# A change to a kernel

A Trainium2 kernel in raw Bass. Each change is traced through the code before it is run; then its result is given, and at the end why.

## The inputs

From the reference program:

~~~python
kernel_name = 'mk_perceiver_d1_seqx_r4_e59c96'
~~~

The reference program's inputs, by name, type and shape:

~~~text
x: float32 [2, 256, 256]
ctx_1024: float32 [2, 4096, 256]
itok_BxS_0_255: int32 [2, 256]
L0_xattn_Wqkv: float32 [4, 768, 256]
L0_xattn_bqkv: float32 [4, 768]
L0_xattn_Wo: float32 [4, 256, 256]
L0_xattn_bo: float32 [4, 256]
L0_xattn_Wq_c: float32 [4, 256, 256]
L0_xattn_Wkv_c: float32 [4, 512, 256]
L0_xattn_Wo_c: float32 [4, 256, 256]
L0_xattn_Wg: float32 [4, 1024, 256]
L0_xattn_Wu: float32 [4, 1024, 256]
L0_xattn_Wd: float32 [4, 256, 1024]
L0_xattn_n1: float32 [4, 256]
L0_xattn_n2: float32 [4, 256]
L0_xattn_n3: float32 [4, 256]
L0_xattn_nf: float32 [256]
L0_attn_wq: float32 [256, 256]
L0_attn_wkv: float32 [512, 256]
L0_attn_wo: float32 [256, 256]
L0_attn_gamma: float32 [256]
L0_attn_beta: float32 [256]
L0_ffn_w_gate: float32 [1024, 256]
L0_ffn_w_up: float32 [1024, 256]
L0_ffn_w_down: float32 [256, 1024]
~~~

## The kernel

This version passes the check below. Parts that the changes do not touch are left out, as marked.

~~~python
from contextlib import ExitStack
import concourse.bass as bass
from concourse import mybir
F32 = mybir.dt.float32
BF16 = mybir.dt.bfloat16
I32 = mybir.dt.int32
ALU = mybir.AluOpType
ACT = mybir.ActivationFunctionType
AX_X = mybir.AxisListType.X
P = 128
B, L, D = 2, 256, 256
H, HD = 16, 16
NL = 4
S_CTX = 4096
LOOKBACK = 128
F = 1024
QT = L // P
KT = D // P
HT = H // KT
FT = F // P
# ... lines 21 to 24 left out
MAGIC = 12582912.0
# ... lines 26 to 29 left out
C_ID, C_CAUSAL, C_HEAD, C_COS, C_SIN, C_IOTA, C_BAND, C_CORNER = 0, 128, 384, 392, 424, 456, 584, 712
# ... lines 31 to 33 left out
NSELF, NCROSS = len(SELF), len(CROSS)
GROUPS = [(0, b, *g) for b in range(B) for g in SELF] + [(1, b, *g) for b in range(B) for g in CROSS]
NG = len(GROUPS)
S0, S1, C0, C1 = 0, NSELF, B * NSELF, B * NSELF + NCROSS
WINDOW = [(blk, k, half) for blk in range(QT) for k in range(KT) for half in range(2)] + [("corner", 0, 0)]
NORMS = 3 * B
SBANKS, PBANKS, DBANKS = 3, 2, 2
LAYER_USES = (
    [u for b in range(B) for u in (f"n0{b}", f"qk{b}0", f"qk{b}1", f"v{b}", f"tq{b}0", f"tq{b}1")]
    + [u for b in range(B) for u in (f"oT{b}", f"wo{b}", f"n1{b}", f"kv{b}", f"qc{b}0", f"qc{b}1")]
# ... lines 44 to 57 stand in the diff
        at[u] = (n % DBANKS, seen[n % DBANKS])
        seen[n % DBANKS] += 1
    return at, seen
LAYER_AT, LAYER_TOTAL = bank_order(LAYER_USES)
TAIL_AT, _ = bank_order(TAIL_USES)
def perceiver(nc, x_in, ctx_in, seg_in, wa_in, wb_in, wc_in, nrm_in, bias_in, vec_in, wt_in, wf_in, const_in, out):
    stack = ExitStack()
    with stack:
        def sb(name, shape, dt=F32):
            return stack.enter_context(nc.sbuf_tensor(name, shape, dt))
        def ps(name):
            return stack.enter_context(nc.psum_tensor(name, [P, 512], F32))
        def sem(name):
            return stack.enter_context(nc.semaphore(name))
        X0 = sb("X0", [P, 4, D])
        X = sb("X", [P, 4, D])
        hs = sb("hs", [P, 4, D])
        hT = [sb(f"hT{b}", [P, KT, L]) for b in range(B)]
        WAB = sb("WAB", [P, WA_N + WB_N])
# ... lines 77 to 79 left out
        bias = sb("bias", [P, 4 * D])
        vec = sb("vec", [P, 3 * D])
        WT = sb("WT", [P, KT * 4 * D])
# ... lines 83 to 85 left out
        HID = [sb(f"HID{b}", [P, 2 * QT * 2 * D]) for b in range(B)]
        QK = [HID[b][:, 0:QT * 2 * D].rearrange("p (t n) -> p t n", t=QT) for b in range(B)]
        QR = [HID[b][:, QT * 2 * D:].rearrange("p (t n) -> p t n", t=QT) for b in range(B)]
        AT = [HID[b][:, :].rearrange("p (f n) -> p f n", f=FT) for b in range(B)]
        V = [sb(f"V{b}", [P, QT, D]) for b in range(B)]
        QM = [sb(f"QM{b}", [P, KT, HT, L]) for b in range(B)]
        kTs = [sb(f"kTs{b}", [P, KT, L]) for b in range(B)]
        Pr = sb("Pr", [P, 3, 512])
        PT = sb("PT", [P, 3, 512])
        ON = sb("ON", [P, B * QT * D])
        On = [ON[:, b * QT * D:(b + 1) * QT * D].rearrange("p (t n) -> p t n", t=QT) for b in range(B)]
        RT = ON[:, :].rearrange("p (t n) -> p t n", t=QT)
        oT = [sb(f"oT{b}", [P, KT, L]) for b in range(B)]
# ... lines 99 to 104 left out
        SG = sb("SG", [P, 2, L])
# ... lines 106 to 132 left out
        maskB = sb("maskB", [P, 4, P], BF16)
        maskG = sb("maskG", [P, QT, P], BF16)
        bst = sb("bst", [P, 8, QT, 6])
        mv = sb("mv", [P, 8, QT, 2])
# ... lines 137 to 143 stand in the diff
        WQ = WAB[:, 0:3 * 1024].bitcast(BF16).rearrange("p (w n) -> p w n", w=3)
        xq = mA[:, :, :].rearrange("p t n -> p (t n)").bitcast(BF16).rearrange("p (t n) -> p t n", t=4)
        xqT = [mB[:, 2 * b:2 * b + 2, :].rearrange("p t n -> p (t n)").bitcast(BF16)
               .rearrange("p (k n) -> p k n", k=KT) for b in range(B)]
        am = sb("am", [P, 4, 4])
        am2 = sb("am2", [P, 4, 4])
        sgu = sb("sgu", [P, 4, 3])
        psS = [ps(f"psS{i}") for i in range(SBANKS)]
        psP = [ps(f"psP{i}") for i in range(PBANKS)]
        psO = ps("psO")
        psD = [ps(f"psD{i}") for i in range(DBANKS)]
        c_ld, x_ld, seg_ld, vec_ld = sem("c_ld"), sem("x_ld"), sem("seg_ld"), sem("vec_ld")
        wa_ld, wb_ld, wc_ld, nrm_ld, bias_ld = sem("wa_ld"), sem("wb_ld"), sem("wc_ld"), sem("nrm_ld"), sem("bias_ld")
        wt_ld, wf_ld, ct_ld, g_ct_ld = sem("wt_ld"), sem("wf_ld"), sem("ct_ld"), sem("g_ct_ld")
        d_full = [sem(f"d_full{i}") for i in range(DBANKS)]
        d_free = [sem(f"d_free{i}") for i in range(DBANKS)]
        consts_set = sem("consts_set")
        nb_set = sem("nb_set")
        few_done = sem("few_done")
        x_first = sem("x_first")
        ss_set, ms_set, rstd_set, h_set = (sem(n) for n in ("ss_set", "ms_set", "rstd_set", "h_set"))
        cos_set, sin_set, qr_set = (sem(n) for n in ("cos_set", "sin_set", "qr_set"))
        xbo_set = sem("xbo_set")
        s_full, s_max, s_exp, t_full, t_copied, pv_done = (
            sem(n) for n in ("s_full", "s_max", "s_exp", "t_full", "t_copied", "pv_done"))
        rl_set, on_set = sem("rl_set"), sem("on_set")
        mask_cmp, mask_set = sem("mask_cmp"), sem("mask_set")
        or_copied, crl_set, con_set = sem("or_copied"), sem("crl_set"), sem("con_set")
        gu_full, hid_set, y_full, y_free = sem("gu_full"), sem("hid_set"), sem("y_full"), sem("y_free")
        g_rel, g_cmp, g_mask, g_kv_full, g_kv_set = (
            sem(n) for n in ("g_rel", "g_cmp", "g_mask", "g_kv_full", "g_kv_set"))
        g_s_full, g_bmax, g_max, g_exp, g_t_full, g_t_copied, g_pv_done = (
            sem(n) for n in ("g_s_full", "g_bmax", "g_max", "g_exp", "g_t_full", "g_t_copied", "g_pv_done"))
        g_dm, g_nmr, g_al, g_lr, g_scaled, g_added = (
            sem(n) for n in ("g_dm", "g_nmr", "g_al", "g_lr", "g_scaled", "g_added"))
        sg_set = sem("sg_set")
        ln_var, ln_rstd = sem("ln_var"), sem("ln_rstd")
        v_step = sem("v_step")
# ... lines 182 to 187 stand in the diff
        stored = sem("stored")
        ident = const[:, C_ID:C_ID + P]
        headmask = const[:, C_HEAD:C_HEAD + HT]
        cos = const[:, C_COS:C_COS + QT * HD].rearrange("p (t d) -> p t d", t=QT)
# ... lines 192 to 194 left out
        corner = const[:, C_CORNER:C_CORNER + HD]
# ... lines 196 to 203 left out
        Wt = WT[:, :].rearrange("p (w k n) -> p w k n", w=4, k=KT)
        def filled(l, use):
            k, n = (LAYER_AT if use in LAYER_AT else TAIL_AT)[use]
            return d_full[k], l * LAYER_TOTAL[k] + n + 1
        def free_for(l, use):
            k, n = (LAYER_AT if use in LAYER_AT else TAIL_AT)[use]
            return d_free[k], l * LAYER_TOTAL[k] + n + 1
        def emptied(l, use):
            k, n = (LAYER_AT if use in LAYER_AT else TAIL_AT)[use]
            return d_free[k], l * LAYER_TOTAL[k] + n + 2
        def bank(use):
            return psD[(LAYER_AT if use in LAYER_AT else TAIL_AT)[use][0]]
        def full(use):
            return d_full[(LAYER_AT if use in LAYER_AT else TAIL_AT)[use][0]]
        def free(use):
            return d_free[(LAYER_AT if use in LAYER_AT else TAIL_AT)[use][0]]
        def heads(ap):
            return ap.rearrange("p t (h d) -> p (t h) d", d=HD)
        def tiles(ap):
            return ap.rearrange("p (a n) -> p a n", a=2)
        def GU(t):
            return QM[t // 2][:, :, :, :].rearrange("p k h n -> p (k h n)")[:, (t % 2) * 2048:(t % 2) * 2048 + F]
        def GR(t):
            return QM[t // 2][:, :, :, :].rearrange("p k h n -> p (k h n)")[:, (t % 2) * 2048 + F:(t % 2) * 2048 + 2 * F]
        def GQ(t):
            return AT[t // 2][:, :, :].rearrange("p f n -> p (f n)").bitcast(BF16)[:, (t % 2) * 2048:(t % 2) * 2048 + F]
        def GQT(t):
            return AT[t // 2][:, :, :].rearrange("p f n -> p (f n)").bitcast(BF16)[:, (t % 2) * 2048 + F:(t % 2) * 2048 + 2 * F]
# ... lines 232 to 275 left out
        def _(pe):
# ... lines 277 to 371 left out
            def out_T(l, b, use, src, ready, value):
                pe.wait_ge(ready, value)
                transposes(l, use, src, b)
            def out_proj(l, b, use, W, source):
                pe.wait_ge(*emptied(l, source))
                pe.wait_ge(*free_for(l, use))
                for t in range(QT):
                    mm = project(l, use, t * D, lambda k: oT[b][:, k, t * P:(t + 1) * P], lambda k: W[:, k, :])
                mm.then_inc(full(use), 1)
# ... lines 381 to 508 left out
            with pe.Fori(0, NL - 1) as l:
# ... lines 510 to 521 left out
                        qkv(l + 1, 0, 2)
                for k in range(KT):
                    rotated_T(l + 1, 0, k)
# ... lines 525 to 544 stand in the diff
                mm.then_inc(full(f"wk{b}"), 1)
                pe.wait_ge(*free_for(NL, f"wv{b}"))
# ... lines 547 to 559 stand in the diff
                    pe.wait_ge(sig_set, i - SBANKS + 1)
                S = psS[i % SBANKS]
                if blk == "corner":
                    for k in range(KT):
                        mm = pe.matmul(S[:, k * P:(k + 1) * P].rearrange("p (h q) -> p h q", h=HT), kTs[b][:, k, 0:P],
                                       QM[b][:, k, :, P:P + HD], start=(k == 0), stop=True, skip_group_check=True)
                else:
                    mm = pe.matmul(S[:, :].rearrange("p (h q) -> p h q", h=4), kTs[b][:, k, blk * P:(blk + 1) * P],
# ... lines 568 to 578 stand in the diff
                    for h in range(H):
                        mm = pe.matmul(psO[0:HD, D + h * HD:D + (h + 1) * HD], T[:, h * HD:(h + 1) * HD],
                                       V[b][:, 0, h * HD:(h + 1) * HD], start=False, stop=True, skip_group_check=True)
                else:
# ... lines 583 to 601 stand in the diff
                    for t in range(QT):
# ... lines 603 to 634 stand in the diff
                act.wait_ge(ready, value)
                for t in range(QT):
                    a = nc.scalar.activation(hs[:, 2 * b + t, :], X[:, 2 * b + t, :], ACT.Square,
                                             accum_out=ss[:, i * B + b, t:t + 1])
                a.then_inc(ss_set, 1)
            def masked_q(src, b, k, heads_of=range(HT)):
                for h in heads_of:
                    a = nc.scalar.activation(QM[b][:, k, h, :], src, ACT.Copy, scale=headmask[:, h:h + 1])
                return a
            def self_qk(l, b, half):
                use = f"tq{b}1"
                if half == 0:
                    act.wait_ge(*filled(l, use))
                    nc.scalar.activation(kTs[b][:, 1, :], bank(use)[:, L:2 * L], ACT.Copy)
                    masked_q(bank(use)[:, 0:L], b, 1, range(HT // 2))
                else:
                    masked_q(bank(use)[:, 0:L], b, 1, range(HT // 2, HT)).then_inc(free(use), 1)
            def exp(l, i):
# ... lines 653 to 657 left out
                for j in range(nh):
                    s = q * H + h0 + j
                    a = nc.scalar.activation(Pr[:, i % 3, j * keys:(j + 1) * keys],
                                             psS[i % SBANKS][:, j * keys:(j + 1) * keys], ACT.Exp,
                                             bias=nm[:, b, s:s + 1], accum_out=total[:, b, s:s + 1])
                a.then_inc(s_exp, 1)
            def copy_oT(l, b, use):
                act.wait_ge(*filled(l, use))
                a = nc.scalar.activation(oT[b][:, :, :].rearrange("p k n -> p (k n)"), bank(use)[:, :], ACT.Copy)
                a.then_inc(free(use), 1)
            def cross_qm(l, b, half):
                use = f"qc{b}1"
                if half == 0:
                    act.wait_ge(*filled(l, use))
                    masked_q(bank(use)[:, 0:L], b, 1, range(HT // 2))
                else:
                    masked_q(bank(use)[:, 0:L], b, 1, range(HT // 2, HT)).then_inc(free(use), 1)
# ... lines 675 to 678 left out
            def further_blocks(l, b, nx):
                with act.If(nx > 0):
                    with act.Fori(0, nx) as j:
                        c = act.snap((l * B + b) * nx + j)
                        for i, (q, h0, nh, keys) in enumerate(CROSS):
# ... lines 684 to 686 left out
                            for m in range(nh):
                                s = q * H + h0 + m
                                a = nc.scalar.activation(Pr[:, i % 3, m * P:(m + 1) * P],
                                                         psS[2 * (i % 2)][:, m * P:(m + 1) * P], ACT.Exp,
                                                         bias=nmN[:, b, s:s + 1], accum_out=lB[:, b, s:s + 1])
# ... lines 692 to 695 left out
            def gate(l, b, f):
                n = b * FT + f
                act.wait_ge(gu_full, l * B * FT + n + 1)
# ... lines 699 to 705 stand in the diff
                    S1 + 1: lambda: copy_oT(l, 0, "oT0"), S1 + 3: lambda: squares(1, 0, *emptied(l, "wo0")),
                    S1 + 7: lambda: cross_qm(l, 0, 0), S1 + 8: lambda: cross_qm(l, 0, 1),
                    C0 + 1: lambda: copy_oT(l, 1, "oT1"), C0 + 3: lambda: squares(1, 1, *emptied(l, "wo1")),
                    C0 + 7: lambda: (cross_qm(l, 1, 0), cross_qm(l, 1, 1)),
                    C1 + 2: lambda: copy_oT(l, 0, "coT0"), C1 + 4: lambda: squares(2, 0, *emptied(l, "cwo0")),
                }
                for first, end in ((S0, C1), (C1, NG)):
# ... lines 713 to 721 stand in the diff
                    if f == 1:
                        copy_oT(l, 1, "coT1")
                    if f == 3:
                        squares(2, 1, *emptied(l, "cwo1"))
# ... lines 726 to 732 left out
            with act.Fori(0, NL - 1) as l:
                attention(l, nx)
                hidden_0(l)
                for f in range(FT):
                    gate(l, 1, f)
                    if f == 0:
# ... lines 739 to 786 stand in the diff
            def done(ins):
                steps[0] += 1
                ins.then_inc(v_step, 1)
                dve.wait_ge(v_step, steps[0])
            def mean_square(l, i, b):
                dve.wait_ge(ss_set, l * NORMS + i * B + b + 1)
                dve.tensor_scalar(ms[:, i * B + b, :], ss[:, i * B + b, :], 1.0 / D, RMS_EPS, ALU.mult, ALU.add)\
                   .then_inc(ms_set, 1)
# ... lines 795 to 800 left out
            def weigh_T(l, i, b):
                use = f"n{i}{b}"
                dve.wait_ge(nrm_ld, l * 16 + 16)
                dve.wait_ge(*filled(l, use))
# ... lines 805 to 807 left out
                v.then_inc(free(use), 1)
            def biased_qkv(l, b, part):
                if part == 0:
                    dve.wait_ge(bias_ld, l * 16 + 16)
                if part < QT:
                    use = f"qk{b}{part}"
                    dve.wait_ge(*filled(l, use))
# ... lines 815 to 831 left out
            def masked_q(src, b, n=HT, h0=0):
                return dve.tensor_tensor(QM[b][:, 0, h0:h0 + n, :], src.unsqueeze(1).broadcast_to([P, n, L]),
                                         headmask[:, h0:h0 + n].unsqueeze(2).broadcast_to([P, n, L]), ALU.mult)
# ... lines 835 to 867 left out
            def down_residual(l, b):
                dve.wait_ge(y_full, l * B + b + 1)
                x = X[:, 2 * b:2 * b + 2, :]
                dve.tensor_tensor(x, x, tiles(psO[:, :]), ALU.add).then_inc(y_free, 1)
            def cross_qm(l, b, half):
                use = f"qc{b}0"
                if half == 0:
                    dve.wait_ge(*filled(l, use))
                    masked_q(bank(use)[:, 0:L], b, HT // 2)
                else:
                    masked_q(bank(use)[:, 0:L], b, HT // 2, HT // 2).then_inc(free(use), 1)
# ... lines 879 to 921 left out
            def hidden(l, b, f):
                n = b * FT + f
                dve.wait_ge(sg_set, l * B * FT + n + 1)
                dve.tensor_tensor(AT[b][:, f, :], SG[:, n % 2, :], psS[(GU_FIRST + n) % SBANKS][:, L:2 * L], ALU.mult)\
                   .then_inc(hid_set, 1)
            def layernorm(n, b, src, dst, last):
# ... lines 928 to 933 left out
                dve.tensor_scalar(lve[:, n, :], mv[:, n, :, 1], LN_EPS, None, ALU.add).then_inc(ln_var, 1)
# ... lines 935 to 939 left out
            def quantise_scales(t, n, src, which):
                a = (am, am2)[which]
                done(dve.tensor_reduce(a[:, t:t + n, 0], src, AX_X, ALU.max, apply_absolute_value=True))
                done(dve.tensor_scalar(a[:, t:t + n, 1], a[:, t:t + n, 0], 1e-5, None, ALU.max))
                done(dve.reciprocal(a[:, t:t + n, 2], a[:, t:t + n, 1]))
                dve.tensor_scalar(a[:, t:t + n, 3], a[:, t:t + n, 1], 1.0 / 127.0, None, ALU.mult)
                done(dve.tensor_scalar(a[:, t:t + n, 2], a[:, t:t + n, 2], 127.0, None, ALU.mult))
            def round_tile(src, t, which, dst, done_set):
                a = (am, am2)[which]
                done(dve.tensor_scalar(src, src, a[:, t, 2:3], MAGIC, ALU.mult, ALU.add))
                done(dve.tensor_scalar(src, src, MAGIC, 127.0, ALU.subtract, ALU.min))
                dve.tensor_scalar(dst, src, -128.0, None, ALU.max).then_inc(done_set, 1)
            def attention(l, nx):
                between = {
# ... lines 954 to 958 left out
                    S1 + 2: lambda: (dve.wait_ge(xbo_set, l * B + 1), residual(l, 0, "wo0")),
                    S1 + 4: lambda: mean_square(l, 1, 0), S1 + 5: lambda: normalise(l, 1, 0),
                    S1 + 6: lambda: (weigh_T(l, 1, 0), cross_kv(l, 0)),
                    S1 + 7: lambda: cross_qm(l, 0, 0), S1 + 8: lambda: cross_qm(l, 0, 1),
                    C0: lambda: self_out(l, 1),
# ... lines 964 to 970 stand in the diff
                }
                for first, end in ((S0, C1), (C1, NG)):
                    max_(l, first)
# ... lines 974 to 994 left out
            dve.sem_inc(y_free, 1)
            dve.sem_inc(g_kv_full, 1)
            dve.wait_ge(x_ld, 16)
            layernorm(0, 0, X0, X, lambda v: v.then_inc(x_first, 1))
            mean_square(0, 0, 0)
            layernorm(1, 1, X0, X, lambda v: v.then_inc(x_first, 1))
# ... lines 1001 to 1021 left out
            dve.tensor_tensor(maskB[:, :, :], mA[:, :, :], mB[:, :, :], ALU.add).then_inc(mask_set, 1)
# ... lines 1023 to 1027 left out
            with dve.Fori(0, NL - 1) as l:
# ... lines 1029 to 1045 left out
                add_sines(l + 1, 0)
                hidden(l, 1, 7)
                for half in range(2):
                    self_qk(l + 1, 0, half)
# ... lines 1050 to 1063 stand in the diff
                                                 vec[:, 0:D], ALU.mult, ALU.mult)
# ... lines 1065 to 1091 stand in the diff
                n = m.shape[1]
# ... lines 1093 to 1145 stand in the diff
            def rsqrt(l, i, b):
                pool.wait_ge(ms_set, l * NORMS + i * B + b + 1)
                nc.gpsimd.tensor_tensor(rstd[:, i * B + b, :], ms[:, i * B + b, :], mhalf[:, :], ALU.pow)\
                    .then_inc(rstd_set, 1)
            def ln_rsqrt(n):
                pool.wait_ge(ln_var, n + 1)
                nc.gpsimd.tensor_tensor(lrs[:, n, :], lve[:, n, :], mhalf[:, :], ALU.pow).then_inc(ln_rstd, 1)
            def sines(l, b, first=False):
                for t in range(QT):
                    pool.wait_ge(*emptied(l, f"qk{b}{t}"))
                if not first:
                    pool.wait_ge(qr_set, l * B + b)
                    if b == 0:
                        pool.wait_ge(*filled(l - 1, "coT1"))
# ... lines 1160 to 1172 left out
            def further_blocks(l, b, nx):
                with pool.If(nx > 0):
                    nc.gpsimd.tensor_tensor(segR[:, :], segF[:, :], step[:, :], ALU.subtract).then_inc(g_rel, 1)
                    pool.wait_ge(g_rel, 2 * (l * B + b) * (nx + 1) + 1)
                    nc.gpsimd.tensor_tensor(segL[:, :], segR[:, :], look[:, :], ALU.subtract).then_inc(g_rel, 1)
                    with pool.Fori(0, nx) as j:
# ... lines 1179 to 1188 left out
                        nc.gpsimd.tensor_tensor(lR[:, b, :], lR[:, b, :], al[:, b, :], ALU.mult).then_inc(g_lr, 1)
# ... lines 1190 to 1196 left out
            def attention(l, nx):
                rsqrt(l, 0, 1)
                add_bo(l, 1)
                sines(l, 1)
                rsqrt(l, 1, 0)
                rsqrt(l, 1, 1)
                further_blocks(l, 0, nx)
                rsqrt(l, 2, 0)
                further_blocks(l, 1, nx)
                rsqrt(l, 2, 1)
            pool.wait_ge(pool_set, 1)
# ... lines 1208 to 1215 left out
            pool.wait_ge(consts_set, 2)
            with pool.Fori(0, NL - 1) as l:
                attention(l, nx)
                rsqrt(l + 1, 0, 0)
# ... lines 1220 to 1238 stand in the diff
def constants():
    import numpy as np
    c = np.zeros((P, C_N), np.float32)
    p = np.arange(P)
# ... lines 1243 to 1264 left out
def kernel(**inputs):
# ... lines 1266 to 1269 left out
    X, A, G = "L0_xattn_", "L0_attn_", "L0_ffn_"
# ... lines 1271 to 1278 left out
    bias = np.concatenate([a[X + "bqkv"], a[X + "bo"]], -1)
    vec = np.concatenate([a[X + "nf"], a[A + "gamma"], a[A + "beta"]])[None, :]
# ... lines 1281 to 1292 left out
~~~

## The check

Each version is built for the chip and then run in the instruction-level simulator with its race detector on. The run must end, and the outputs must be finite and agree with the reference within bounds. A version can fail by a data race, a semaphore race, a deadlock, NaN or inf, wrong values, a read of memory that it has not written, or a refusal by the build. The simulator fills memory that was never written with NaN and refuses most reads of bytes that still belong to an earlier tile.

## Change 1, to the kernel above

~~~diff
--- before.py
+++ after.py
@@ -44,14 +44,14 @@
     + [u for b in range(B) for u in (f"coT{b}", f"cwo{b}", f"n2{b}")]
 )
 TAIL_USES = (
-    [u for b in range(B) for u in (f"an{b}", f"wq0{b}", f"wq1{b}", f"wk{b}", f"wv{b}")] + ["sum"]
-    + [u for b in range(B) for u in (f"moT{b}", f"mwo{b}")]
-    + [u for b in range(B) for u in (f"fn{b}",)]
-    + [f"{w}{t}{j}" for t in range(2 * B) for j in range(2) for w in "gu"]
-    + [u for t in range(2 * B) for u in (f"gT{t}", f"d{t}")]
+    ["sum"] + [u for b in range(B) for u in (f"an{b}", f"wq0{b}", f"wq1{b}", f"wk{b}", f"wv{b}")]
+    + ["moT0", "mwo0", "fn0", "moT1", "mwo1", "gT0", "d0", "fn1"] + [u for t in range(1, 4) for u in (f"gT{t}", f"d{t}")]
 )
 KV_BANK = ("qc11", "n20")
 GU_FIRST = (NG - 2) % 3
+NW = len(WINDOW)
+ABS_CHUNKS = 4
+ABS_AT = [1, 2, 3, 4, 5, 6, 7, 10, S1 + 5, S1 + 9, S1 + 10, S1 + 11]
 def bank_order(uses):
     seen, at = [0] * DBANKS, {}
     for n, u in enumerate(uses):
@@ -137,7 +137,9 @@
         lve = sb("lve", [P, 8, QT])
         lrs = sb("lrs", [P, 8, QT])
         ones = sb("ones", [P, P])
-        asum = sb("asum", [P, 3])
+        asum = sb("asum", [P, 3 * ABS_CHUNKS])
+        awsum = sb("awsum", [P, 3])
+        negmagic = sb("negmagic", [P, 1])
         WF = sb("WF", [P, 3, 2048])
         mw = sb("mw", [P, 3])
         rw = sb("rw", [P, 3])
@@ -182,6 +184,8 @@
         an_set = sem("an_set")
         ws_full, sig_set, tau_set, wpv_done = sem("ws_full"), sem("sig_set"), sem("tau_set"), sem("wpv_done")
         mo_set = sem("mo_set")
+        qg_full, qg_free, qu_full, qu_free = sem("qg_full"), sem("qg_free"), sem("qu_full"), sem("qu_free")
+        gq_scale_set, gq_scaled, gq_clamped = sem("gq_scale_set"), sem("gq_scaled"), sem("gq_clamped")
         asum_set, mw_set, tern_set, sgu_set = sem("asum_set"), sem("mw_set"), sem("tern_set"), sem("sgu_set")
         pool_set, tern_step = sem("pool_set"), sem("tern_step")
         xq_set, gq_set = sem("xq_set"), sem("gq_set")
@@ -525,20 +529,17 @@
                 down(l, 1)
             attention(NL - 1, nx)
             hidden_0(NL - 1)
-            for f in range(FT):
-                gate_up(NL - 1, 1, f)
-                if f == 0:
-                    down(NL - 1, 0)
-            down(NL - 1, 1)
-            pe.wait_ge(wt_ld, 16)
-            for b in range(B):
+            def window_T(b):
                 pe.wait_ge(an_set, b + 1)
                 transposes(NL, f"an{b}", hs[:, 2 * b:2 * b + 2, :], b)
+            def window_q(b):
+                pe.wait_ge(wt_ld, 16)
                 pe.wait_ge(*emptied(NL, f"an{b}"))
                 for m in range(KT):
                     pe.wait_ge(*free_for(NL, f"wq{m}{b}"))
                     project(NL, f"wq{m}{b}", 0, lambda k: Wt[:, 0, k, m * P:(m + 1) * P],
                             lambda k: hT[b][:, k, :]).then_inc(full(f"wq{m}{b}"), 1)
+            def window_kv(b):
                 pe.wait_ge(*free_for(NL, f"wk{b}"))
                 for m in range(KT):
                     mm = project(NL, f"wk{b}", m * L, lambda k: Wt[:, 1, k, m * P:(m + 1) * P], lambda k: hT[b][:, k, :])
@@ -547,13 +548,9 @@
                 for t in range(QT):
                     mm = project(NL, f"wv{b}", t * D, lambda k: hT[b][:, k, t * P:(t + 1) * P], lambda k: Wt[:, 2, k, :])
                 mm.then_inc(full(f"wv{b}"), 1)
-            pe.wait_ge(asum_set, 3)
-            pe.wait_ge(pool_set, 1)
-            pe.wait_ge(*free_for(NL, "sum"))
-            pe.matmul(bank("sum")[:, 0:3], ones[:, :], asum[:, :], start=True, stop=True).then_inc(full("sum"), 1)
             def window_scores(i):
-                b, (blk, k, half) = i // 9, WINDOW[i % 9]
-                if i % 9 == 0:
+                b, (blk, k, half) = i // NW, WINDOW[i % NW]
+                if i % NW == 0:
                     for use in (f"wq0{b}", f"wq1{b}", f"wk{b}"):
                         pe.wait_ge(*emptied(NL, use))
                 if i >= SBANKS:
@@ -568,11 +565,13 @@
                                    QM[b][:, k, 4 * half:4 * half + 4, blk * P:(blk + 1) * P], start=True, stop=True)
                 mm.then_inc(ws_full, 1)
             def window_pv(i):
-                b, (blk, k, half) = i // 9, WINDOW[i % 9]
-                if i % 9 == 0:
+                b, (blk, k, half) = i // NW, WINDOW[i % NW]
+                if i % NW == 0:
                     pe.wait_ge(*emptied(NL, f"wv{b}"))
                     if b:
                         pe.wait_ge(mo_set, b)
+                    else:
+                        pe.wait_ge(y_free, NL * B + 1)
                 pe.wait_ge(tau_set, i + 1)
                 T = PT[:, i % 3, :]
                 if blk == "corner":
@@ -583,19 +582,10 @@
                     for j in range(4):
                         h = k * HT + 4 * half + j
                         mm = pe.matmul(psO[:, blk * D + h * HD:blk * D + (h + 1) * HD], T[:, j * P:(j + 1) * P],
-                                       V[b][:, blk, h * HD:(h + 1) * HD], start=(i % 9 == 0 and j == 0), stop=True,
+                                       V[b][:, blk, h * HD:(h + 1) * HD], start=(i % NW == 0 and j == 0), stop=True,
                                        skip_group_check=True)
                 mm.then_inc(wpv_done, 1)
-            window_scores(0)
-            window_scores(1)
-            for i in range(18):
-                if i + 2 < 18:
-                    window_scores(i + 2)
-                window_pv(i)
-            for b in range(B):
-                out_T(NL, b, f"moT{b}", On[b], mo_set, b + 1)
-                out_proj(NL, b, f"mwo{b}", Wt[:, 3, :, :], f"moT{b}")
-            for b in range(B):
+            def rounded_T(b):
                 pe.wait_ge(xq_set, 2 * b + 2)
                 pe.wait_ge(*free_for(NL, f"fn{b}"))
                 for k in range(KT):
@@ -603,32 +593,70 @@
                         mm = pe.transpose(bank(f"fn{b}")[:, :].bitcast(BF16)[:, k * L + t * P:k * L + (t + 1) * P],
                                           xq[:, 2 * b + t, k * P:(k + 1) * P], identB[:, :])
                 mm.then_inc(full(f"fn{b}"), 1)
-            pe.wait_ge(tern_set, 3)
-            for t in range(4):
-                pe.wait_ge(*emptied(NL, f"fn{t // 2}"))
+            def quantised_gate_up(t):
+                if t == 0:
+                    pe.wait_ge(tern_set, 2)
+                if t % 2 == 0:
+                    pe.wait_ge(*emptied(NL, f"fn{t // 2}"))
                 for j in range(2):
-                    for w in range(2):
-                        use = f"{'gu'[w]}{t}{j}"
-                        pe.wait_ge(*free_for(NL, use))
+                    for w, (ready, used) in enumerate(((qg_full, qg_free), (qu_full, qu_free))):
+                        if 2 * t + j:
+                            pe.wait_ge(used, 2 * t + j)
                         Wx = WQ[:, w, :].rearrange("p (k n) -> p k n", k=KT)
                         for k in range(KT):
-                            mm = pe.matmul(bank(use)[:, :], xqT[t // 2][:, k, (t % 2) * P:(t % 2 + 1) * P],
+                            mm = pe.matmul(psP[w][:, :], xqT[t // 2][:, k, (t % 2) * P:(t % 2 + 1) * P],
                                            Wx[:, k, j * 512:(j + 1) * 512], start=(k == 0), stop=(k == KT - 1))
-                        mm.then_inc(full(use), 1)
-            WDq = WQ[:, 2, :].rearrange("p (f n) -> p f n", f=FT)
-            for t in range(4):
+                        mm.then_inc(ready, 1)
+            def quantised_down(t):
                 pe.wait_ge(gq_set, t + 1)
                 pe.wait_ge(*free_for(NL, f"gT{t}"))
                 for f in range(FT):
                     mm = pe.transpose(bank(f"gT{t}")[:, :].bitcast(BF16)[:, f * P:(f + 1) * P],
                                       GQ(t)[:, f * P:(f + 1) * P], identB[:, :])
                 mm.then_inc(full(f"gT{t}"), 1)
+                pe.wait_ge(tern_set, 3)
                 pe.wait_ge(*emptied(NL, f"gT{t}"))
                 pe.wait_ge(*free_for(NL, f"d{t}"))
                 for f in range(FT):
-                    mm = pe.matmul(bank(f"d{t}")[:, 0:D], GQT(t)[:, f * P:(f + 1) * P], WDq[:, f, :],
-                                   start=(f == 0), stop=(f == FT - 1))
+                    mm = pe.matmul(bank(f"d{t}")[:, 0:D], GQT(t)[:, f * P:(f + 1) * P],
+                                   WQ[:, 2, f * D:(f + 1) * D], start=(f == 0), stop=(f == FT - 1))
                 mm.then_inc(full(f"d{t}"), 1)
+            pe.wait_ge(asum_set, 3 * ABS_CHUNKS)
+            pe.wait_ge(pool_set, 1)
+            pe.wait_ge(*free_for(NL, "sum"))
+            pe.matmul(bank("sum")[:, 0:3 * ABS_CHUNKS], ones[:, :], asum[:, :], start=True, stop=True)\
+              .then_inc(full("sum"), 1)
+            for f in range(FT):
+                gate_up(NL - 1, 1, f)
+                if f == 0:
+                    down(NL - 1, 0)
+                if f == 5:
+                    window_T(0)
+                if f == 6:
+                    window_q(0)
+            window_kv(0)
+            down(NL - 1, 1)
+            between = {4: lambda: window_T(1), 6: lambda: window_q(1), 7: lambda: window_kv(1),
+                       NW + 1: lambda: out_T(NL, 0, "moT0", On[0], mo_set, 1),
+                       NW + 2: lambda: out_proj(NL, 0, "mwo0", Wt[:, 3, :, :], "moT0"),
+                       NW + 8: lambda: rounded_T(0)}
+            window_scores(0)
+            window_scores(1)
+            for i in range(2 * NW):
+                if i + 2 < 2 * NW:
+                    window_scores(i + 2)
+                between.get(i, lambda: None)()
+                window_pv(i)
+            quantised_gate_up(0)
+            out_T(NL, 1, "moT1", On[1], mo_set, 2)
+            out_proj(NL, 1, "mwo1", Wt[:, 3, :, :], "moT1")
+            quantised_gate_up(1)
+            quantised_down(0)
+            rounded_T(1)
+            for t in range(1, 4):
+                if t < 3:
+                    quantised_gate_up(t + 1)
+                quantised_down(t)
         @block.scalar
         def _(act):
             def squares(i, b, ready, value):
@@ -699,7 +727,7 @@
                 if n >= 2:
                     act.wait_ge(hid_set, l * B * FT + n - 1)
                 nc.scalar.activation(SG[:, n % 2, :], psS[(GU_FIRST + n) % SBANKS][:, 0:L], ACT.Silu).then_inc(sg_set, 1)
-            def attention(l, nx):
+            def attention(l, nx, last=False):
                 between = {
                     0: lambda: squares(0, 1, y_free, l * B + 1),
                     8: lambda: self_qk(l, 1, 0), 9: lambda: self_qk(l, 1, 1),
@@ -713,9 +741,19 @@
                     for i in range(first, end):
                         exp(l, i)
                         between.get(i, lambda: None)()
+                        if last and i in ABS_AT:
+                            sum_abs(ABS_AT.index(i))
                     b = int(first == C1)
                     cross_outputs(l, b)
                     further_blocks(l, b, nx)
+            def sum_abs(n):
+                if n == 0:
+                    act.wait_ge(wf_ld, 16)
+                else:
+                    act.wait_ge(asum_set, n)
+                w, at = n // ABS_CHUNKS, n % ABS_CHUNKS * 512
+                nc.scalar.activation(SG[:, :, :].rearrange("p a n -> p (a n)"), WF[:, w, at:at + 512],
+                                     ACT.Abs, accum_out=asum[:, n:n + 1]).then_inc(asum_set, 1)
             def hidden_0(l):
                 for f in range(FT):
                     gate(l, 0, f)
@@ -739,48 +777,61 @@
                         squares(0, 0, y_free, l * B + 2)
                 for half in range(2):
                     self_qk(l + 1, 0, half)
-            attention(NL - 1, nx)
+            attention(NL - 1, nx, last=True)
             hidden_0(NL - 1)
+            def window_qm(b):
+                act.wait_ge(*filled(NL, f"wq1{b}"))
+                masked_q(bank(f"wq1{b}")[:, 0:L], b, 1).then_inc(free(f"wq1{b}"), 1)
+            def window_v(b):
+                act.wait_ge(*filled(NL, f"wv{b}"))
+                nc.scalar.activation(V[b][:, :, :].rearrange("p t n -> p (t n)"), bank(f"wv{b}")[:, :], ACT.Copy)\
+                  .then_inc(free(f"wv{b}"), 1)
+            def ternary(w):
+                act.wait_ge(tern_step, w + 1)
+                nc.scalar.activation(WQ[:, w, :], WF[:, w, :], ACT.Sign, bias=negmagic[:, :]).then_inc(tern_set, 1)
+            def quantised_gates(t):
+                act.wait_ge(sgu_set, t // 2 * 2 + 2)
+                for j in range(2):
+                    act.wait_ge(qg_full, 2 * t + j + 1)
+                    nc.scalar.activation(GR(t)[:, j * 512:(j + 1) * 512], psP[0][:, :], ACT.Silu,
+                                         scale=sgu[:, t, 0:1]).then_inc(qg_free, 1)
+            def scale_hidden(t):
+                act.wait_ge(gq_scale_set, t + 1)
+                nc.scalar.activation(GU(t), GU(t), ACT.Copy, scale=am2[:, t, 2:3], bias=MAGIC).then_inc(gq_scaled, 1)
+            def unbias_hidden(t):
+                act.wait_ge(gq_clamped, t + 1)
+                nc.scalar.activation(GQ(t), GU(t), ACT.Copy, bias=-MAGIC).then_inc(gq_set, 1)
+            def copy_hidden_T(t):
+                act.wait_ge(*filled(NL, f"gT{t}"))
+                nc.scalar.activation(GQT(t), bank(f"gT{t}")[:, :].bitcast(BF16), ACT.Copy).then_inc(free(f"gT{t}"), 1)
             for f in range(FT):
                 gate(NL - 1, 1, f)
                 if f == 0:
                     squares(0, 0, y_free, (NL - 1) * B + 2)
-            squares(0, 1, y_free, (NL - 1) * B + 3)
-            act.wait_ge(wf_ld, 16)
-            for w in range(3):
-                if w:
-                    act.wait_ge(asum_set, w)
-                nc.scalar.activation(AT[0][:, :, :].rearrange("p f n -> p (f n)"), WF[:, w, :],
-                                     ACT.Abs, accum_out=asum[:, w:w + 1]).then_inc(asum_set, 1)
-            for b in range(B):
-                act.wait_ge(*filled(NL, f"wq1{b}"))
-                a = masked_q(bank(f"wq1{b}")[:, 0:L], b, 1)
-                a.then_inc(free(f"wq1{b}"), 1)
-                act.wait_ge(*filled(NL, f"wv{b}"))
-                a = nc.scalar.activation(V[b][:, :, :].rearrange("p t n -> p (t n)"), bank(f"wv{b}")[:, :], ACT.Copy)
-                a.then_inc(free(f"wv{b}"), 1)
-            for i in range(18):
-                n = 2 * P if WINDOW[i % 9][0] == "corner" else 512
+            window_qm(0)
+            window_v(0)
+            squares(0, 1, y_free, NL * B + 1)
+            between = {1: lambda: ternary(0), 3: lambda: ternary(1), 5: lambda: ternary(2),
+                       6: lambda: window_qm(1), 7: lambda: window_v(1), NW + 1: lambda: copy_oT(NL, 0, "moT0")}
+            for i in range(2 * NW):
+                n = 2 * P if WINDOW[i % NW][0] == "corner" else 512
                 act.wait_ge(ws_full, i + 1)
                 if i >= 3:
                     act.wait_ge(tau_set, i - 2)
                 nc.scalar.activation(Pr[:, i % 3, 0:n], psS[i % SBANKS][:, 0:n], ACT.Sigmoid).then_inc(sig_set, 1)
-            for b in range(B):
-                act.wait_ge(*filled(NL, f"moT{b}"))
-                a = nc.scalar.activation(oT[b][:, :, :].rearrange("p k n -> p (k n)"), bank(f"moT{b}")[:, :], ACT.Copy)
-                a.then_inc(free(f"moT{b}"), 1)
-            for t in range(4):
-                act.wait_ge(sgu_set, 2)
-                for j in range(2):
-                    use = f"g{t}{j}"
-                    act.wait_ge(*filled(NL, use))
-                    a = nc.scalar.activation(GR(t)[:, j * 512:(j + 1) * 512], bank(use)[:, :], ACT.Silu,
-                                             scale=sgu[:, t, 0:1])
-                    a.then_inc(free(use), 1)
-            for t in range(4):
-                act.wait_ge(*filled(NL, f"gT{t}"))
-                a = nc.scalar.activation(GQT(t), bank(f"gT{t}")[:, :].bitcast(BF16), ACT.Copy)
-                a.then_inc(free(f"gT{t}"), 1)
+                between.get(i, lambda: None)()
+            quantised_gates(0)
+            copy_oT(NL, 1, "moT1")
+            scale_hidden(0)
+            quantised_gates(1)
+            unbias_hidden(0)
+            copy_hidden_T(0)
+            for t in range(1, 4):
+                scale_hidden(t)
+                if t < 3:
+                    quantised_gates(t + 1)
+                unbias_hidden(t)
+                copy_hidden_T(t)
         @block.vector
         def _(dve):
             steps = [0]
@@ -964,7 +1015,7 @@
                     C0 + 2: lambda: (dve.wait_ge(xbo_set, l * B + 2), residual(l, 1, "wo1")),
                     C0 + 3: lambda: (mean_square(l, 1, 1), normalise(l, 1, 1)),
                     C0 + 4: lambda: weigh_T(l, 1, 1), C0 + 5: lambda: cross_kv(l, 1),
-                    C0 + 6: lambda: (cross_qm(l, 1, 0), cross_qm(l, 1, 1)),
+                    C0 + 6: lambda: cross_qm(l, 1, 0), C0 + 7: lambda: cross_qm(l, 1, 1),
                     C1: lambda: cross_out(l, 0), C1 + 3: lambda: residual(l, 0, "cwo0"),
                     C1 + 4: lambda: (mean_square(l, 2, 0), normalise(l, 2, 0)),
                     C1 + 5: lambda: weigh_T(l, 2, 0),
@@ -1050,14 +1101,7 @@
                 down_residual(l, 1)
             attention(NL - 1, nx)
             hidden_0(NL - 1)
-            for f in range(FT):
-                hidden(NL - 1, 1, f)
-                if f == 0:
-                    down_residual(NL - 1, 0)
-            down_residual(NL - 1, 1)
-            dve.wait_ge(vec_ld, 16)
-            for b in range(B):
-                mean_square(NL, 0, b)
+            def final_norm(b):
                 dve.wait_ge(rstd_set, NL * NORMS + b + 1)
                 for t in range(QT):
                     v = dve.scalar_tensor_tensor(hs[:, 2 * b + t, :], X[:, 2 * b + t, :], rstd[:, b, t:t + 1],
@@ -1065,27 +1109,95 @@
                 done(v)
                 x = X0[:, 2 * b:2 * b + 2, :]
                 done(dve.tensor_tensor(x, x, hs[:, 2 * b:2 * b + 2, :], ALU.add))
-                layernorm(2 + b, b, X0, hs, lambda v: v.then_inc(an_set, 1))
-            for b in range(B):
+            def window_T(b):
                 dve.wait_ge(*filled(NL, f"an{b}"))
-                v = dve.tensor_copy(hT[b][:, :, :].rearrange("p k n -> p (k n)"), bank(f"an{b}")[:, :])
-                v.then_inc(free(f"an{b}"), 1)
+                dve.tensor_copy(hT[b][:, :, :].rearrange("p k n -> p (k n)"), bank(f"an{b}")[:, :])\
+                   .then_inc(free(f"an{b}"), 1)
+            def window_qm(b):
                 dve.wait_ge(*filled(NL, f"wq0{b}"))
-                v = masked_q(bank(f"wq0{b}")[:, 0:L], b)
-                v.then_inc(free(f"wq0{b}"), 1)
+                masked_q(bank(f"wq0{b}")[:, 0:L], b).then_inc(free(f"wq0{b}"), 1)
+            def window_k(b):
                 dve.wait_ge(*filled(NL, f"wk{b}"))
-                v = dve.tensor_copy(kTs[b][:, :, :].rearrange("p k n -> p (k n)"), bank(f"wk{b}")[:, :])
-                v.then_inc(free(f"wk{b}"), 1)
+                dve.tensor_copy(kTs[b][:, :, :].rearrange("p k n -> p (k n)"), bank(f"wk{b}")[:, :])\
+                   .then_inc(free(f"wk{b}"), 1)
+            def window_out(b):
+                dve.wait_ge(wpv_done, (b + 1) * NW)
+                dve.tensor_copy(On[b][:, :, :].rearrange("p t n -> p (t n)"), psO[:, :]).then_inc(mo_set, 1)
+            def window_norm(b):
+                dve.wait_ge(*filled(NL, f"mwo{b}"))
+                dve.tensor_tensor(X[:, 2 * b:2 * b + 2, :], hs[:, 2 * b:2 * b + 2, :], tiles(bank(f"mwo{b}")[:, :]), ALU.add)\
+                   .then_inc(free(f"mwo{b}"), 1)
+                dve.wait_ge(*emptied(NL, f"mwo{b}"))
+                layernorm(4 + 2 * b, b, X, hs, done)
+            def window_residual(b):
+                x, z = X0[:, 2 * b:2 * b + 2, :], hs[:, 2 * b:2 * b + 2, :]
+                done(dve.tensor_tensor(z, z, vec[:, D:2 * D].unsqueeze(1).broadcast_to([P, QT, D]), ALU.mult))
+                done(dve.tensor_tensor(z, z, vec[:, 2 * D:3 * D].unsqueeze(1).broadcast_to([P, QT, D]), ALU.add))
+                done(dve.tensor_tensor(x, x, z, ALU.add))
+            def round_tokens(b):
+                quantise_scales(b * 2, 2, hs[:, 2 * b:2 * b + 2, :], 0)
+                for w in range(2):
+                    dve.tensor_scalar(sgu[:, 2 * b:2 * b + 2, w], am[:, 2 * b:2 * b + 2, 3], mw[:, w:w + 1], None, ALU.mult)\
+                       .then_inc(sgu_set, 1)
+                ts = (2 * b, 2 * b + 1)
+                for t in ts:
+                    v = dve.tensor_scalar(hs[:, t, :], hs[:, t, :], am[:, t, 2:3], MAGIC, ALU.mult, ALU.add)
+                done(v)
+                for t in ts:
+                    v = dve.tensor_scalar(hs[:, t, :], hs[:, t, :], MAGIC, 127.0, ALU.subtract, ALU.min)
+                done(v)
+                for t in ts:
+                    dve.tensor_scalar(xq[:, t, :], hs[:, t, :], -128.0, None, ALU.max).then_inc(xq_set, 1)
+            def rounded_T(b):
+                dve.wait_ge(*filled(NL, f"fn{b}"))
+                dve.tensor_copy(xqT[b][:, :, :].rearrange("p k n -> p (k n)"),
+                                bank(f"fn{b}")[:, :].bitcast(BF16)[:, 0:KT * L]).then_inc(free(f"fn{b}"), 1)
+            def quantised_hidden(t):
+                dve.wait_ge(sgu_set, t // 2 * 2 + 2)
+                for j in range(2):
+                    dve.wait_ge(qu_full, 2 * t + j + 1)
+                    dve.wait_ge(qg_free, 2 * t + j + 1)
+                    dve.scalar_tensor_tensor(GU(t)[:, j * 512:(j + 1) * 512], psP[1][:, :],
+                                             sgu[:, t, 1:2], GR(t)[:, j * 512:(j + 1) * 512], ALU.mult, ALU.mult)\
+                       .then_inc(qu_free, 1)
+            def hidden_scales(t):
+                dve.wait_ge(qu_free, 2 * t + 2)
+                quantise_scales(t, 1, GU(t).unsqueeze(1), 1)
+                dve.tensor_scalar(sgu[:, t, 2:3], am2[:, t, 3:4], mw[:, 2:3], None, ALU.mult).then_inc(gq_scale_set, 1)
+            def clamp_hidden(t):
+                dve.wait_ge(gq_scaled, t + 1)
+                dve.tensor_scalar(GU(t), GU(t), MAGIC + 127.0, MAGIC - 128.0, ALU.min, ALU.max).then_inc(gq_clamped, 1)
+            def output(t):
+                dve.wait_ge(gq_scale_set, t + 1)
+                dve.wait_ge(*filled(NL, f"d{t}"))
+                dve.scalar_tensor_tensor(X[:, t, :], bank(f"d{t}")[:, 0:D], sgu[:, t, 2:3], X0[:, t, :],
+                                         ALU.mult, ALU.add).then_inc(free(f"d{t}"), 1)
             dve.wait_ge(*filled(NL, "sum"))
-            v = dve.tensor_scalar(mw[:, :], bank("sum")[:, 0:3], 1.0 / (F * D), 1e-5, ALU.mult, ALU.max)
-            v.then_inc(free("sum"), 1)
+            dve.tensor_reduce(awsum[:, :], bank("sum")[:, 0:3 * ABS_CHUNKS].rearrange("p (w c) -> p w c", w=3), AX_X,
+                              ALU.add).then_inc(free("sum"), 1)
             dve.wait_ge(*emptied(NL, "sum"))
+            done(dve.tensor_scalar(mw[:, :], awsum[:, :], 1.0 / (F * D), 1e-5, ALU.mult, ALU.max))
             dve.reciprocal(rw[:, :], mw[:, :]).then_inc(mw_set, 1)
-            for i in range(18):
+            dve.wait_ge(vec_ld, 16)
+            between = {0: lambda: down_residual(NL - 1, 0), 1: lambda: mean_square(NL, 0, 0), 2: lambda: final_norm(0),
+                       3: lambda: layernorm(2, 0, X0, hs, lambda v: v.then_inc(an_set, 1)), 5: lambda: window_T(0),
+                       6: lambda: window_qm(0)}
+            for f in range(FT):
+                hidden(NL - 1, 1, f)
+                between.get(f, lambda: None)()
+            window_k(0)
+            down_residual(NL - 1, 1)
+            between = {0: lambda: mean_square(NL, 0, 1), 1: lambda: final_norm(1),
+                       2: lambda: layernorm(3, 1, X0, hs, lambda v: v.then_inc(an_set, 1)),
+                       4: lambda: window_T(1), 6: lambda: window_qm(1), 7: lambda: window_k(1),
+                       NW: lambda: window_out(0), NW + 2: lambda: window_norm(0), NW + 4: lambda: window_residual(0),
+                       NW + 5: lambda: layernorm(5, 0, X0, hs, done), NW + 6: lambda: round_tokens(0),
+                       NW + 8: lambda: rounded_T(0)}
+            for i in range(2 * NW):
                 dve.wait_ge(sig_set, i + 1)
                 if i >= 3:
                     dve.wait_ge(wpv_done, i - 2)
-                if WINDOW[i % 9][0] == "corner":
+                if WINDOW[i % NW][0] == "corner":
                     o, p, m = PT[:, i % 3, 0:2 * P], Pr[:, i % 3, 0:2 * P], corner
                 else:
                     o, p, m = PT[:, i % 3, :], Pr[:, i % 3, :], band
@@ -1093,53 +1205,33 @@
                 h = o.shape[1] // n
                 dve.tensor_tensor(o.rearrange("p (h q) -> p h q", q=n), p.rearrange("p (h q) -> p h q", q=n),
                                   m.unsqueeze(1).broadcast_to([P, h, n]), ALU.mult).then_inc(tau_set, 1)
-                if i == 9:
-                    dve.wait_ge(wpv_done, 9)
-                    dve.tensor_copy(On[0][:, :, :].rearrange("p t n -> p (t n)"), psO[:, :]).then_inc(mo_set, 1)
-            dve.wait_ge(wpv_done, 18)
-            dve.tensor_copy(On[1][:, :, :].rearrange("p t n -> p (t n)"), psO[:, :]).then_inc(mo_set, 1)
-            for b in range(B):
-                x, y, z = (a[:, 2 * b:2 * b + 2, :] for a in (X0, X, hs))
-                dve.wait_ge(*filled(NL, f"mwo{b}"))
-                v = dve.tensor_tensor(y, z, tiles(bank(f"mwo{b}")[:, :]), ALU.add)
-                v.then_inc(free(f"mwo{b}"), 1)
-                dve.wait_ge(*emptied(NL, f"mwo{b}"))
-                layernorm(4 + 2 * b, b, X, hs, done)
-                done(dve.tensor_tensor(z, z, vec[:, D:2 * D].unsqueeze(1).broadcast_to([P, QT, D]), ALU.mult))
-                done(dve.tensor_tensor(z, z, vec[:, 2 * D:3 * D].unsqueeze(1).broadcast_to([P, QT, D]), ALU.add))
-                done(dve.tensor_tensor(x, x, z, ALU.add))
-                layernorm(5 + 2 * b, b, X0, hs, done)
-                quantise_scales(b * 2, 2, z, 0)
-                for t in (2 * b, 2 * b + 1):
-                    round_tile(hs[:, t, :], t, 0, xq[:, t, :], xq_set)
-            for w in range(2):
-                dve.tensor_scalar(sgu[:, :, w], am[:, :, 3], mw[:, w:w + 1], None, ALU.mult).then_inc(sgu_set, 1)
-            for b in range(B):
-                dve.wait_ge(*filled(NL, f"fn{b}"))
-                v = dve.tensor_copy(xqT[b][:, :, :].rearrange("p k n -> p (k n)"),
-                                    bank(f"fn{b}")[:, :].bitcast(BF16)[:, 0:KT * L])
-                v.then_inc(free(f"fn{b}"), 1)
-            dve.wait_ge(sgu_set, 2)
-            for t in range(4):
-                for j in range(2):
-                    dve.wait_ge(*filled(NL, f"u{t}{j}"))
-                    dve.wait_ge(*emptied(NL, f"g{t}{j}"))
-                    v = dve.scalar_tensor_tensor(GU(t)[:, j * 512:(j + 1) * 512], bank(f"u{t}{j}")[:, :],
-                                                 sgu[:, t, 1:2], GR(t)[:, j * 512:(j + 1) * 512], ALU.mult, ALU.mult)
-                    v.then_inc(free(f"u{t}{j}"), 1)
-                for j in range(2):
-                    dve.wait_ge(*emptied(NL, f"u{t}{j}"))
-                quantise_scales(t, 1, GU(t).unsqueeze(1), 1)
-                round_tile(GU(t), t, 1, GQ(t), gq_set)
-            done(dve.tensor_scalar(sgu[:, :, 2], am2[:, :, 3], mw[:, 2:3], None, ALU.mult))
-            for t in range(4):
-                dve.wait_ge(*filled(NL, f"d{t}"))
-                v = dve.scalar_tensor_tensor(X[:, t, :], bank(f"d{t}")[:, 0:D], sgu[:, t, 2:3], X0[:, t, :],
-                                             ALU.mult, ALU.add)
-                v.then_inc(free(f"d{t}"), 1)
+                between.get(i, lambda: None)()
+            window_out(1)
+            quantised_hidden(0)
+            window_norm(1)
+            hidden_scales(0)
+            window_residual(1)
+            clamp_hidden(0)
+            layernorm(7, 1, X0, hs, done)
+            quantised_hidden(1)
+            round_tokens(1)
+            hidden_scales(1)
+            rounded_T(1)
+            clamp_hidden(1)
+            quantised_hidden(2)
+            output(0)
+            hidden_scales(2)
+            quantised_hidden(3)
+            clamp_hidden(2)
+            output(1)
+            hidden_scales(3)
+            clamp_hidden(3)
+            output(2)
+            output(3)
         @block.gpsimd
         def _(pool):
             pool.memset(mhalf[:, :], -0.5)
+            pool.memset(negmagic[:, :], -MAGIC)
             pool.memset(step[:, :], float(P))
             pool.memset(look[:, :], float(LOOKBACK))
             pool.memset(ones[:, :], 1.0).then_inc(pool_set, 1)
@@ -1220,19 +1312,16 @@
                 add_bo(l + 1, 0)
                 sines(l + 1, 0)
             attention(NL - 1, nx)
-            for b in range(B):
-                rsqrt(NL, 0, b)
-                ln_rsqrt(2 + b)
             pool.wait_ge(wf_ld, 16)
             pool.wait_ge(mw_set, 1)
-            for w in range(3):
+            nc.gpsimd.tensor_scalar(WF[:, 0, :], WF[:, 0, :], rw[:, 0:1], MAGIC, ALU.mult, ALU.add).then_inc(tern_step, 1)
+            rsqrt(NL, 0, 0)
+            ln_rsqrt(2)
+            for w in range(1, 3):
                 nc.gpsimd.tensor_scalar(WF[:, w, :], WF[:, w, :], rw[:, w:w + 1], MAGIC, ALU.mult, ALU.add)\
                     .then_inc(tern_step, 1)
-                pool.wait_ge(tern_step, 2 * w + 1)
-                nc.gpsimd.tensor_scalar(WF[:, w, :], WF[:, w, :], MAGIC, 1.0, ALU.subtract, ALU.min)\
-                    .then_inc(tern_step, 1)
-                pool.wait_ge(tern_step, 2 * w + 2)
-                nc.gpsimd.tensor_scalar(WQ[:, w, :], WF[:, w, :], -1.0, None, ALU.max).then_inc(tern_set, 1)
+            rsqrt(NL, 0, 1)
+            ln_rsqrt(3)
             for b in range(B):
                 ln_rsqrt(4 + 2 * b)
                 ln_rsqrt(5 + 2 * b)
~~~

### Trace

1. The hunks, in diff order.
 - `TAIL_USES`: new order of the psD uses. `NW`, `ABS_CHUNKS`, `ABS_AT` are added.
 - Buffers: `asum` grows to 12 columns; `awsum` and `negmagic` are new and tiny.
 - Seven semaphores are new: `qg_*`, `qu_*`, `gq_scale_set`, `gq_scaled`, `gq_clamped`.
 - Tensor queue: the tail becomes functions. "sum" moves ahead of the last gate_up run, window 0's `window_T` and `window_q` move inside it, and window 1's set-up goes into a `between` table in the window loop. Quantised gate/up moves to `psP`.
 - Scalar queue: `sum_abs` runs in the last attention with SG as scratch. `ternary` uses Sign, and new hidden scale/unbias functions are added.
 - Vector queue: `cross_qm(l,1,1)` moves to C0+7, and the tail is interleaved.
 - GpSimd queue: `negmagic` memset; one ternary pass per weight, between the rsqrt calls.

2. psD numbering. `at[u] = (n % DBANKS, ...)` with 2 banks.
 - Bank 0: sum 0, wq00 1, wk0 2, an1 3, wq11 4, wv1 5, mwo0 6, moT1 7, gT0 8, fn1 9, d1, d2, d3.
 - Bank 1: an0 0, wq10 1, wv0 2, wq01 3, wk1 4, moT0 5, fn0 6, mwo1 7, d0 8, gT1, gT2, gT3.
 - `LAYER_USES` has 12+12+6 = 30 entries, so 15 per bank and 60 over four layers. The order of issue on the Tensor queue agrees with both lists.

3. `sum_abs` scratch. Does it overwrite SG while the previous layer's `hidden` still reads it? The Scalar queue passes `0: lambda: squares(0, 1, y_free, l * B + 1)` before i=1. At l=3 that is 7: the initial one plus six down residuals. The sixth follows layer 2's last down, which consumes all its hidden tiles. Closed. `ABS_AT` has 12 entries. Chunk n covers weight n//4, columns n%4*512, and `"p (w c) -> p w c", w=3` reduces the same grouping.

4. Is the ternary arithmetic the same? WF becomes MAGIC + k with k rounded. Sign(MAGIC + k − MAGIC) gives −1, 0 or 1, which equals the old clamp. Scalar `ternary(w)` waits `tern_step` w+1, GpSimd raises it once per weight, and `negmagic` is written earlier on that same queue. WF is rewritten only after `mw_set`, which follows the "sum" matmul and so `asum_set` 12. Closed.

5. Last gate_up run.
 - f=0: `down(NL-1, 0)` on Tensor, then down residual on Vector, raising `y_free` to 8; Scalar `squares(0, 0, ..., 8)` follows.
 - f=1..3 on Vector: mean square, `final_norm(0)`, layernorm 2. GpSimd answers with rsqrt and `ln_rsqrt(2)` after weight 0.
 - f=5: Tensor `window_T(0)` needs `an_set` 1, raised at Vector f=3, which needs only gate_up 3. It then fills an0, and Vector f=5 empties it.
 - f=6: Tensor fills wq00 and wq10. Vector f=6 empties wq00; Scalar empties wq10 after gate 7.
 - After f=7: `window_kv(0)` is issued, then `down(NL-1, 1)`. Vector does `window_k(0)` and then the residual, giving `y_free` 9.
 No cycle here.

6. First window trips. `window_scores(0)` waits for wq00, wq10 and wk0 to be emptied; all three were filled before the loop. Its psS banks were last read by `hidden`, which precedes `window_k(0)` on Vector, so the wk0 wait covers them. `window_pv(0)` waits `y_free` 9 before writing psO. Closed.

7. Middle trips, batch 1 set-up on Tensor. The loop body is `window_scores(i + 2)`, then `between.get(i, ...)()`, then `window_pv(i)`.
 - i=4: scores(6), then `window_T(1)`. `an_set` 2 comes from Vector trip 2, already reachable. Vector trip 4 empties an1.
 - i=6: scores(8), then `window_q(1)` fills wq01 and wq11. Vector trip 6 empties wq01 and Scalar trip 6 empties wq11.
 - i=7: 9 < 18, so `window_scores(9)` comes first, and `7: lambda: window_kv(1)` only after it.

8. Does `window_scores(9)` need something that `window_kv(1)` produces? `WINDOW` has 2·2·2 + 1 = 9 entries, so NW = 9, b = 9//9 = 1 and 9 % 9 = 0. The branch `if i % NW == 0:` therefore runs `for use in (f"wq0{b}", f"wq1{b}", f"wk{b}"): pe.wait_ge(*emptied(NL, use))`, wk1 included.
 - wk1 is bank 1, position 4. `emptied` gives `d_free[1]` ≥ 60 + 4 + 2 = 66.
 - Reached so far: the starting 1 that `free_for` implies, 60 for the layers, then an0, wq10, wv0 and wq01: 65.
 - The 66th is Vector `window_k(1)`, whose first line is `dve.wait_ge(*filled(NL, f"wk{b}"))`.
 - That fill comes from `mm.then_inc(full(f"wk{b}"), 1)` inside `window_kv(1)`, whose only call is `between[7]`, behind the wait on the same queue.

9. Could another engine raise `d_free[1]` to 66? The next bank-1 uses, moT0 and fn0, are filled still later on Tensor, so their releases come later still. The Vector entry at 7 is `window_k(1)` and it waits for the fill. Scalar trip 7 is `window_v(1)`, which waits for wv1 (bank 0), also filled by `window_kv(1)`. A wait on the queue holds the instructions behind it; the Trainium skill's PSUM page lets weight loads be pulled ahead but keeps matmuls in program order, and here the blocked wait precedes their dispatch. The wait cannot be met.

10. State at the stop. Tensor has finished `window_pv(6)` and stands at i=7 before scores(9). Scalar has sigmoids 7 and 8 available (`ws_full` 9) but halts in `window_v(1)` after sigmoid 7. Vector halts in `window_k(1)` after tau 7. GpSimd halts at `ln_rsqrt(4)`, since layernorm 4 comes at Vector trip NW+2. Nothing breaks the cycle.

11. Remaining places, briefly.
 - The old code ran both batches' kv projections before any scores, so this wait was harmless there; only the interleaving creates the cycle.
 - `qg_*`/`qu_*`: round n waits `used` ≥ n, and each consumer increments once per half. They balance.
 - `cross_qm(l, 1, 1)` at C0+7 matches the trip where Scalar already does its halves. The Tensor attention loop is left out, so its order is not judged.
 - The WF load is issued on lines left out; nothing printed makes it depend on the tail.

12. Weighing. No earlier race is shown by the printed lines through trip 6. The cycle Tensor scores(9) → wk1 emptied → Vector `window_k(1)` → wk1 filled → Tensor `window_kv(1)`, queued behind scores(9), occurs on every schedule. The forecast is a hang at window trip 7.

Verdict before the run: it deadlocks (chance of passing: 2 in 100).

### Result

The version deadlocked.

~~~text
DeadlockException: Deadlock detected!
simulate(): machine quiescent with 11 timeline(s) still parked — deadlock:
  Core 0: PE waits for ACT, ACT waits for PE.
  The program has branches, so an instruction said to be still to come may never run.
  Core 0: PE is stuck at I-3180 (EventSemaphore, just before kernel.py:564): d_free1 (Sem116) is 65 and must be >= 66. ACT I-4689 (Activation, kernel.py:694) would add 1, but comes 7 instructions after I-4678, where ACT is stuck; 7 more instructions would add to it.
  Core 0: ACT is stuck at I-4678 (Activation, kernel.py:787): d_full0 (Sem113) is 65 and must be >= 66. PE I-3191 (Matmult, kernel.py:290) would add 1, but comes 9 instructions after I-3180, where PE is stuck; 7 more instructions would add to it.
  Core 0: PL is stuck at I-6808 (TensorTensor, kernel.py:1244): ln_var (Sem165) is 4 and must be >= 5. DVE I-6276 (TensorScalarPtr, kernel.py:985) would add 1, but comes 15 instructions after I-6252, where DVE is stuck; 3 more instructions would add to it.
  Core 0: SP is stuck at I-238 (
~~~

## Trying a fix

Step 8 found it: PE stands in `window_scores(9)` at d_free1 65 of 66, while `window_kv(1)`, whose wv1 fill would raise ACT's d_full0 from 65 to 66, follows at trip 7. That call must come before those scores; trip 6, after `window_q(1)`, suits.

~~~diff
--- before.py
+++ after.py
@@ -637,5 +637,5 @@
             window_kv(0)
             down(NL - 1, 1)
-            between = {4: lambda: window_T(1), 6: lambda: window_q(1), 7: lambda: window_kv(1),
+            between = {4: lambda: window_T(1), 6: lambda: (window_q(1), window_kv(1)),
                        NW + 1: lambda: out_T(NL, 0, "moT0", On[0], mo_set, 1),
                        NW + 2: lambda: out_proj(NL, 0, "mwo0", Wt[:, 3, :, :], "moT0"),
~~~

At trip 6 wk1 needs d_free1 65 and wv1 needs d_free0 66, raised by the Vector and Scalar `window_qm(1)` of trip 6. Those need only `ws_full` 7 and `wpv_done` 4, both already reached. Trip 7 then empties wk1 for scores(9), and bank order is unchanged. The later tail counts balance when traced, but it has never run, and a race or wrong value there is the remaining risk. Chance of passing: 87 in 100.

The patched version passed the check.

The run confirms that moving `window_kv(1)` to trip 6 cures the fault; the patched version was not run on a chip. `window_pv(6)` now stands behind the emptying of wq01 and wq11. The forecast's "Those need only `ws_full` 7 and `wpv_done` 4" is false: Scalar also waits for `tau_set` 4, Vector for `sig_set` 7, and each for the fill of the bank that it reads, wq11 for Scalar and wq01 for Vector. The forecast also leans on `project` and `layernorm`, whose bodies are left out in whole or in part.

## Why change 1 failed

A wait on a queue holds everything behind it, so it can be met only if no release that it counts depends on a later instruction of that queue. Here the 66th release of d_free1 depends on `window_kv(1)`, which stood behind the wait in `window_scores(9)` on the Tensor queue, so no schedule escapes the hang. Before the change, both batches' projections stood ahead of `window_scores(0)`. The Trainium skill's page on debugging hangs lists unsatisfiable semaphore waits as a cause, so a chip would hang too (not run).

The trace in hindsight. Step 8 decided it. Step 9 also found Scalar held by wv1, and step 10 placed GpSimd at `ln_rsqrt(4)`, matching ln_var 4 against 5.

Step 5 is false in "which needs only gate_up 3": `final_norm(0)` also waits for `rstd_set`, raised by GpSimd after `mean_square`, itself behind Scalar's squares. Its no-cycle finding stands, since the run reached the window loop.

Steps 3, 5 and 6 lean on `gate_up` and `down`, whose bodies are left out. The passing run of the patched version supports the kept arithmetic and counts in steps 4 and 11; it settles nothing about the chip.

To carry over. When set-up for a later batch is moved into a software-pipelined loop, list by index what the prefetch call in the same trip waits for, follow each release back through the other queues, and check that every call of the prefetching queue on which it depends stands earlier on that queue.
